# A change to a kernel

A Trainium2 kernel in raw Bass. Each change is traced through the code before it is run; then its result is given, and at the end why.

## The inputs

The reference program's inputs, by name, type and shape:

~~~text
L0_attn_x: float32 [4, 512, 512]
L0_attn_Wq: float32 [512, 2048]
L0_attn_Wk: float32 [512, 2048]
L0_attn_Wv: float32 [512, 2048]
L0_attn_Wa: float32 [512, 2048]
L0_attn_ba: float32 [2048]
L0_attn_Wb: float32 [512, 16]
L0_attn_bb: float32 [16]
L0_attn_Wg: float32 [512, 2048]
L0_attn_Wo: float32 [2048, 512]
L0_attn_cqw: float32 [2048, 1, 4]
L0_attn_cqb: float32 [2048]
L0_attn_ckw: float32 [2048, 1, 4]
L0_attn_ckb: float32 [2048]
L0_attn_cvw: float32 [2048, 1, 4]
L0_attn_cvb: float32 [2048]
L0_attn_ln_w: float32 [128]
L0_attn_ln_b: float32 [128]
L0_ffn_W_up: float32 [2048, 512]
L0_ffn_W_gate: float32 [2048, 512]
L0_ffn_W_down: float32 [512, 2048]
~~~

## The kernel

This version passes the check below. Parts that the changes do not touch are left out, as marked.

~~~python
import numpy as np
import concourse.bass as bass
from concourse import mybir
from contextlib import ExitStack
F32 = mybir.dt.float32
F32R = mybir.dt.float32r
ALU = mybir.AluOpType
ACT = mybir.ActivationFunctionType
AX = mybir.AxisListType
P = 128
B, S, HID = 4, 512, 512
NH, DV, KW = 16, 128, 4
E = 2048
HB = NH * B
CH = 32
NCH = S // CH
BL = 8
NBL = CH // BL
PAIRS = BL * (BL - 1) // 2
KT = HID // P
TOK = B * S
CT = B * CH
Z_MIN = -17.25
EPS = 1e-5
assert CT == P and DV == P
def fp32(ap):
    return ap.bitcast(F32)
class Mem:
    def __init__(self, nc, ctx, phase):
        self.nc, self.ctx, self.phase = nc, ctx, phase
    def sb(self, name, shape, dt=F32):
        return self.ctx.enter_context(self.nc.sbuf_tensor(f"{self.phase}_{name}", shape, dt))
    def ps(self, name):
        return self.ctx.enter_context(self.nc.psum_tensor(f"{self.phase}_{name}", [P, 512], F32))
    def sem(self, name):
        return self.ctx.enter_context(self.nc.semaphore(f"{self.phase}_{name}"))
def make_identity(nc, pool, ident, sem):
    nc.gpsimd.memset(ident[:, :], 0.0).then_inc(sem, 1)
    pool.wait_ge(sem, 1)
    nc.gpsimd.affine_select(out=ident[:, :], in_=ident[:, :], compare_op=ALU.not_equal, fill=1.0,
                            base=0, pattern=[[-1, P]], channel_multiplier=1).then_inc(sem, 1)
def projections(nc, x, w_mats, ba, wb, bb, conv_w, conv_b, scr):
    with ExitStack() as ctx:
        m = Mem(nc, ctx, "pa")
        ident = m.sb("ident", [P, P])
# ... lines 46 to 52 stand in the diff
        cv = [m.sb(f"cv{i}", [P, B, S]) for i in range(3)]
# ... lines 54 to 59 stand in the diff
        ba_sb = m.sb("ba_sb", [P, NH])
        bb_sb = m.sb("bb_sb", [NH, 1])
        beta = cv[0][0:NH, :, :]
        ps = [m.ps(f"ps{i}") for i in range(8)]
        s_const = m.sem("const")
        s_id = m.sem("id")
        s_x = [m.sem(f"x{i}") for i in range(4)]
        s_xt = m.sem("xt")
        s_xhi = m.sem("xhi")
        s_xlo = m.sem("xlo")
        s_wb = m.sem("wb")
        s_bp = m.sem("bp")
        s_beta = m.sem("beta")
        s_bst = m.sem("bst")
        s_bb = m.sem("bb")
        s_w = [m.sem(f"w{i}") for i in range(5)]
        s_whi = m.sem("whi")
        s_wlo = m.sem("wlo")
        s_mm = m.sem("mm")
        s_y = m.sem("y")
        s_zero = m.sem("zero")
        s_tap = m.sem("tap")
        s_silu = m.sem("silu")
        s_z = m.sem("z")
        s_exp = m.sem("exp")
        s_a = m.sem("a")
        s_ra = m.sem("ra")
        s_ng = m.sem("ng")
        s_g = m.sem("g")
        s_pr = m.sem("pr")
        s_vt = m.sem("vt")
        s_st = {n: m.sem(f"st_{n}") for n in ("q", "k", "ng", "vt", "A", "g", "r")}
        x_rows = x.rearrange("b (s p) d -> (b s) p d", p=P)
        NT = TOK // P
        w_dram = [w.rearrange("(k p) (h c) -> p h k c", p=P, c=P) for w in w_mats]
        st_dram = {n: scr[n].rearrange("n c h t -> c h n t") for n in outs}
        A, V, Q, K, G = range(5)
        YB = {V: 0, Q: 1, K: 0}
        CV = {V: 0, Q: 1, K: 2}
        PER_MAT = B
        TILES = 5 * PER_MAT
        bank = [ps[j % 5] for j in range(TILES)]
        N_PR = 21
# ... lines 103 to 114 stand in the diff
                    sp.dma_start(cbias[:, :, n], conv_b[n].rearrange("(h c) -> c h", c=P)).then_inc(s_const, 16)
# ... lines 116 to 124 stand in the diff
                             beta[:, b, :].rearrange("h (c t) -> h c t", t=CH)).then_inc(s_bst, 16)
            sp.wait_ge(s_bst, 16 * B)
            def weights(h):
                sp.wait_ge(s_wlo, 5 * h + 1)
                for mat in range(5):
                    sp.dma_start(w_in[:, mat, :, :], w_dram[mat][:, h, :, :]).then_inc(s_w[mat], 16)
            def head(h, first, left):
                if not first:
                    sp.wait_ge(s_st["ng"], 16 * h)
                sp.dma_start(outs["ng"][:, :, :, :].rearrange("p c b t -> p (c b t)"),
                             scr["beta"][h, :].partition_broadcast(P)).then_inc(s_bb, 16)
                def store(n):
                    sp.dma_start(st_dram[n][:, h, :, :], outs[n][:, :, :, :].rearrange("p n b t -> p n (b t)")).then_inc(s_st[n], 16)
                sp.wait_ge(s_ng, h + 1)
                store("ng")
                sp.wait_ge(s_pr, N_PR * (h + 1))
                store("A")
                for i in range(2):
                    sp.dma_start(scr["r"].rearrange("i n c h b k -> i c h n (b k)")[i, :, h, :, :],
                                 r_out[:, i, :, :, :].rearrange("p n b k -> p n (b k)")).then_inc(s_st["r"], 16)
                sp.wait_ge(s_vt, h + 1)
                store("vt")
                sp.wait_ge(s_silu, 3 * h + 2)
                store("q")
                if left >= 2:
                    weights(h + 2)
                sp.wait_ge(s_g, 4 * h + 8)
                store("g")
                sp.wait_ge(s_silu, 3 * h + 3)
                store("k")
            weights(1)
            head(0, True, NH - 1)
            with sp.Fori(1, NH - 2) as h:
                head(h, False, 2)
            head(NH - 2, False, 1)
            head(NH - 1, False, 0)
            for n in s_st:
                sp.wait_ge(s_st[n], (32 if n == "r" else 16) * NH)
# ... lines 163 to 169 stand in the diff
            at = lambda t, i: t[:, :, :].rearrange("p b (c n i) -> p i b c n", n=NBL, i=BL)[:, i]
            to = lambda t, i: t[:, :, :, :].rearrange("p c b (n i) -> p i b c n", i=BL)[:, i]
# ... lines 172 to 178 stand in the diff
                    n[0] += 1
                    ins.then_inc(s_pr, 1)
                    return n[0]
                def mul(out, in0, in1, after=None):
                    if after:
# ... lines 184 to 189 stand in the diff
                k = mul(to(tI, 1), to(tI, 2), at(av, 1), k)
                k = mul(to(tI, 0), to(tI, 1), at(av, 0), k)
                step(nc.gpsimd.memset(to(tI, mid), 1.0))
                step(nc.gpsimd.tensor_copy(to(tI, mid - 1), at(av, mid - 1)))
                pool.wait_ge(s_ra, h + 1)
                k = mul(to(tI, 6), at(ra, 4), at(ra, 5))
                k = mul(to(tI, 7), to(tI, 6), at(ra, 6), k)
                step(nc.gpsimd.tensor_copy(to(tI, 5), at(ra, 4)))
                if not first:
                    pool.wait_ge(s_st["A"], 16 * h)
                k = mul(to(tA, 1), at(ra, 3), at(ra, 2))
                step(nc.gpsimd.tensor_copy(to(tA, 2), at(ra, 3)))
                k = mul(to(tA, 0), to(tA, 1), at(ra, 1), k)
                step(nc.gpsimd.tensor_copy(to(tA, 4), at(av, 4)))
                k = mul(to(tA, 5), at(av, 4), at(av, 5))
                k = mul(to(tA, 6), to(tA, 5), at(av, 6), k)
                k = mul(to(tA, 7), to(tA, 6), at(av, 7), k)
                if not first:
                    pool.wait_ge(s_st["r"], 32 * h)
                mul(rv[:, 0, :, :, 1:], to(tA, 7)[:, :, :, :-1], to(tI, 0)[:, :, :, 1:], k)
                k = mul(rv[:, 0, :, 1:, 0:1], to(tA, 7)[:, :, :-1, NBL - 1:], to(tI, 0)[:, :, 1:, 0:1])
                for j in range(1, NBL):
                    before = rv[:, 1, :, :, j - 1:j] if j > 1 else rv[:, 0, :, :, 0:1]
                    k = mul(rv[:, 1, :, :, j:j + 1], before, rv[:, 0, :, :, j:j + 1], k)
                step(nc.gpsimd.tensor_copy(rv[:, 1, :, :, 0:1], rv[:, 0, :, :, 0:1]))
                assert n[0] == N_PR
            head(0, True)
            with pool.Fori(1, NH) as h:
                head(h, False)
        @block.scalar
# ... lines 220 to 237 stand in the diff
                def split(mat):
                    if more:
                        act.wait_ge(s_w[mat], 16 * h + 32)
                        act.wait_ge(s_mm, TILES * h + PER_MAT * (mat + 1))
                        split_hi(mat)
                def rows(mat):
                    if mat == V and not first:
                        act.wait_ge(s_tap, 12 * h)
                    if mat == K:
                        act.wait_ge(s_tap, 12 * h + KW)
                    for b in range(B):
                        act.wait_ge(s_mm, TILES * h + PER_MAT * mat + b + 1)
                        nc.scalar.activation(y[YB[mat]][:, b, KW - 1:], bank[PER_MAT * mat + b][:, :], ACT.Copy).then_inc(s_y, 1)
                    split(mat)
                def silu(mat, n=None):
                    act.wait_ge(s_tap, 12 * h + KW * (CV[mat] + 1))
                    src = cv[CV[mat]]
                    if n:
                        if not first:
                            act.wait_ge(s_st[n], 16 * h)
                        out = outs[n][:, :, :, :].rearrange("p c b t -> p b c t")
                        nc.scalar.activation(out, src[:, :, :].rearrange("p b (c t) -> p b c t", t=CH), ACT.Silu).then_inc(s_silu, 1)
                    else:
                        nc.scalar.activation(src[:, :, :], src[:, :, :], ACT.Silu).then_inc(s_silu, 1)
                act.wait_ge(s_z, 4 * h + 4)
                if not first:
                    act.wait_ge(s_pr, N_PR * h)
                    act.wait_ge(s_ng, h)
                nc.scalar.activation(ra[:, :, :], av[:, :, :], ACT.Exp, scale=-1.0).then_inc(s_exp, 1)
                act.wait_ge(s_exp, h + 1)
                nc.scalar.activation(av[:, :, :], av[:, :, :], ACT.Sigmoid).then_inc(s_a, 1)
                split(A)
                rows(V)
                rows(Q)
                silu(V)
                rows(K)
                silu(Q, "q")
                if not first:
                    act.wait_ge(s_st["g"], 16 * h)
                for b in range(B):
                    act.wait_ge(s_mm, TILES * h + PER_MAT * G + b + 1)
                    nc.scalar.activation(outs["g"][:, :, b, :], bank[PER_MAT * G + b][:, :].rearrange("p (c t) -> p c t", t=CH), ACT.Sigmoid).then_inc(s_g, 1)
                split(G)
                silu(K, "k")
            head(0, True, True)
            with act.Fori(1, NH - 1) as h:
                head(h, False, True)
            head(NH - 1, False, False)
        @block.tensor
# ... lines 287 to 297 stand in the diff
                passes = [(w_hi, x_hi), (w_hi, x_lo), (w_lo, x_hi)]
                for k in range(KT):
                    for n, (w, xx) in enumerate(passes):
                        last = nc.tensor.matmul(out, w[:, mat, k, :], xx[:, k, b * S:(b + 1) * S],
                                                start=(k == 0 and n == 0), stop=(k == KT - 1 and n == 2))
# ... lines 303 to 309 stand in the diff
                    pe.wait_ge(s_wlo, 5 * h + mat + 2)
                    for b in range(B):
                        j = PER_MAT * mat + b
                        before = j - 5
                        if before < 0 and j == 0:
                            if not first:
                                pe.wait_ge(s_y, 12 * h)
                        elif before < 0:
                            pe.wait_ge(s_g, 4 * h + j)
                        elif before < PER_MAT:
                            pe.wait_ge(s_z, 4 * h + before + 1)
                        else:
                            pe.wait_ge(s_y, 12 * h + before - PER_MAT + 1)
                        product(bank[j][:, :], mat, b).then_inc(s_mm, 1)
            head(0, True)
            with pe.Fori(1, NH) as h:
                head(h, False)
        @block.vector
# ... lines 328 to 342 stand in the diff
            dve.wait_ge(s_bst, 16 * B)
            tile = lambda t, b: t[:, b, :].rearrange("p (c t) -> p c t", t=CH)
            def scaled_v(h):
                dve.wait_ge(s_silu, 3 * h + 1)
                dve.wait_ge(s_pr, N_PR * (h + 1))
                for b in range(B):
                    out = outs["vt"][:, :, b, :]
                    last = nc.vector.scalar_tensor_tensor(out=out, in0=tile(cv[CV[V]], b), scalar=float(DV) ** 0.5, in1=out,
                                                          op0=ALU.mult, op1=ALU.mult)
                last.then_inc(s_vt, 1)
            def head(h, first, more):
                def split(mat):
                    if more:
                        dve.wait_ge(s_whi, 5 * h + mat + 7)
                        split_lo(mat)
                def taps_of(mat):
                    n = CV[mat]
                    dve.wait_ge(s_y, 12 * h + 4 * n + 4)
                    if not first:
                        dve.wait_ge(s_silu, 3 * h)
                        dve.wait_ge(s_vt, h)
                    if mat == V:
                        dve.wait_ge(s_zero, 3)
                    yy, out = y[YB[mat]], cv[n][:, :, :]
                    tap = lambda k: taps[:, bass.ds(h, 1), n, k:k + 1].rearrange("p a k -> p (a k)")
                    bias = cbias[:, bass.ds(h, 1), n:n + 1].rearrange("p a k -> p (a k)")
                    nc.vector.tensor_scalar(out, yy[:, :, KW - 1:], tap(KW - 1), bias, ALU.mult, ALU.add).then_inc(s_tap, 1)
                    for k in range(KW - 1):
                        dve.wait_ge(s_tap, 12 * h + KW * n + k + 1)
                        nc.vector.scalar_tensor_tensor(out=out, in0=yy[:, :, k:k + S], scalar=tap(k), in1=out,
                                                       op0=ALU.mult, op1=ALU.add).then_inc(s_tap, 1)
                    split(mat)
                for b in range(B):
                    dve.wait_ge(s_mm, TILES * h + PER_MAT * A + b + 1)
                    nc.vector.tensor_scalar(av[:, b, :], bank[PER_MAT * A + b][:, :], ba_sb[:, bass.ds(h, 1)], Z_MIN,
                                            ALU.add, ALU.max).then_inc(s_z, 1)
                dve.wait_ge(s_exp, h + 1)
                nc.vector.tensor_scalar(ra[:, :, :], ra[:, :, :], 1.0, None, ALU.add).then_inc(s_ra, 1)
                dve.wait_ge(s_ra, h + 1)
                dve.wait_ge(s_bb, 16 * h + 16)
                for b in range(B):
                    out = outs["ng"][:, :, b, :]
                    last = nc.vector.scalar_tensor_tensor(out=out, in0=tile(ra, b), scalar=-1.0 / DV, in1=out,
                                                          op0=ALU.mult, op1=ALU.mult)
                last.then_inc(s_ng, 1)
                split(A)
                taps_of(V)
                taps_of(Q)
                scaled_v(h)
                taps_of(K)
                split(G)
            head(0, True, True)
            with dve.Fori(1, NH - 1) as h:
                head(h, False, True)
            head(NH - 1, False, False)
def weight_views(mats):
    return [mats[0].rearrange("(n p) d -> p n d", p=P), mats[1].rearrange("(n p) d -> p n d", p=P),
            mats[2].rearrange("(n p) (m d) -> p n m d", p=P, d=HID)]
def weight_piece(views, i, j):
    return views[i][:, 4 * j:4 * j + 4, :] if i < 2 else views[i][:, j, :, :]
def recurrence(nc, scr, mats, part):
    GR = HB // 4
    off = [sum(BL - 1 - i for i in range(j)) for j in range(BL)]
    HALF, QUART = HB // 2, HB // 4
    with ExitStack() as ctx:
        m = Mem(nc, ctx, "pb")
        kq = [m.sb(f"kq{i}", [P, 2, HB, CH]) for i in range(2)]
        ng = m.sb("ng", [P, HB, CH])
        rr = [m.sb(f"rr{i}", [P, 2, HB, NBL]) for i in range(2)]
        vt = m.sb("vt", [P, HB, CH])
        W = m.sb("W", [P, HB, CH])
        O = [m.sb(f"O{i}", [P, HB, CH]) for i in range(2)]
        X = m.sb("X", [P, HB, CH])
        XT = m.sb("XT", [P, GR, P])
        KTr = m.sb("KT", [P, GR, P])
        Gm = m.sb("Gm", [P, GR, 2, 4, CH])
        mask = m.sb("mask", [P, 2, 4, CH])
        crow = m.sb("crow", [P, HALF, P])
        UT = m.sb("UT", [P, HB, P])
        gst = m.sb("gst", [CH, 2, 512])
# ... lines 423 to 425 left out
        ident = m.sb("ident", [P, P])
        warm = m.sb("warm", [P, 512], mybir.dt.bfloat16)
        ps = [m.ps(f"ps{i}") for i in range(8)]
        psT, psD, wx = ps[0:2], ps[2:6], ps[6:8]
# ... lines 430 to 448 left out
        s_w = m.sem("w")
        s_x = [m.sem(f"x{i}") for i in range(2)]
# ... lines 451 to 487 left out
        def _(sp):
# ... lines 489 to 502 left out
            def compact(c):
# ... lines 504 to 506 left out
                with nc.allow_non_contiguous_dma(reason="compaction to the pairs, once per chunk"):
# ... lines 508 to 523 left out
            def cycle(c, p, kind):
                at, at_d = T_START + T_CH * c, D_START + D_CH * c
                if kind != FIRST:
                    sp.wait_ge(s_x[1], solved(c - 1, 3))
# ... lines 528 to 544 left out
                sp.wait_ge(s_w, 2 * c + 2)
                load(vt[:, :, :], "vt", c + 1, s_vl)
                sp.wait_ge(s_gc, 16 * (BL - 1) * (c + 2))
                sp.wait_ge(s_x[1], solved(c, 0))
# ... lines 549 to 554 left out
                sp.wait_ge(s_x[1], solved(c, 1))
# ... lines 556 to 566 left out
                sp.wait_ge(s_x[1], solved(c, 2))
# ... lines 568 to 604 left out
        def _(pool):
            tt = nc.gpsimd.tensor_tensor
            make_identity(nc, pool, ident, s_id)
# ... lines 608 to 610 left out
            for hf in range(2):
                nc.gpsimd.memset(X[:, HALF * hf:HALF * (hf + 1), :], 0.0).then_inc(s_x[hf], 2)
# ... lines 613 to 696 left out
        def _(act):
            def copy_t(at, j, out, by=1):
                act.wait_ge(s_tp, at + j + 1)
                nc.scalar.activation(out, psT[j % 2][:, :].rearrange("p (g k) -> p g k", g=4), ACT.Copy).then_inc(s_te, by)
# ... lines 701 to 706 left out
            def copy_gram(at, t, j, c, fresh=False, by=1):
# ... lines 708 to 710 left out
                nc.scalar.activation(gst[:, j % 2, :], psT[t % 2][0:CH, :], ACT.Copy).then_inc(s_te, by)
            def copy_key(at, t, w, hf, j, by=1):
# ... lines 713 to 715 left out
                for a, steps in enumerate(window(w)):
                    part = slice(16 - (steps.stop - steps.start), 16)
                    last = nc.scalar.activation(Gm[:, g:g + 4, a, :, steps], src[:, :, 1 - a, :, part], ACT.Copy)
                last.then_inc(s_te, by)
            def copy_x(at, past, c, n, hf, between=None):
                act.wait_ge(s_x[hf], solved(c, n))
                nc.scalar.activation(X[:, HALF * hf:HALF * (hf + 1), BL * n:BL * (n + 1)], x_of[hf], ACT.Copy).then_inc(s_xc[hf], 1)
# ... lines 723 to 727 left out
            def cycle(c, lower, upper, p, kind):
# ... lines 729 to 762 left out
                nc.scalar.activation(ngx[:, :, :], ng[:, HALF:HB, CH // 2:CH], ACT.Copy).then_inc(s_ngx, 1)
# ... lines 764 to 784 left out
            for j in range(4):
                act.wait_ge(s_tp, 4 + j + 1)
                nc.scalar.activation(decay_rows[:, 4 * j:4 * j + 4, :], psT[j % 2][0:HB, :].rearrange("p (c v) -> p c v", c=4), ACT.Copy).then_inc(s_te, 1)
# ... lines 788 to 795 left out
        def _(pe):
# ... lines 797 to 806 left out
            def transposes(at, j, srcs, by=1):
                bank = bank_t(at, j)
                for q, src in enumerate(srcs):
                    last = nc.tensor.transpose(bank[:, q * P:(q + 1) * P], src, ident[:, :])
# ... lines 811 to 942 left out
            for j in range(NCH // 4):
                bank = bank_t(0, 4 + j)
                for q in range(4):
                    decays = all_decays[:, 4 * j + q, :].rearrange("p (h n) -> p h n", n=NBL)[:, :, NBL - 1]
                    last = nc.tensor.transpose(bank[0:HB, q * P:(q + 1) * P], decays, ident[:, :])
# ... lines 948 to 956 left out
        def _(dve):
# ... lines 958 to 971 left out
            def first_v(at, c, hf):
                dve.wait_ge(s_vl, 16 * c + 16)
                dve.wait_ge(s_de, at + D_S[4 * hf + 3] + 1 + 4)
                tt(w_of[hf], w_of[hf], vt[:, HALF * hf:HALF * (hf + 1), 0:BL], ALU.subtract).then_inc(s_w, 1)
            def solve(c, n, hf, early=0):
                k = turn(c, n, hf) + early
                if n == 0:
                    dve.wait_ge(s_w, 2 * c + hf + 1)
# ... lines 980 to 991 left out
                for t in range(BL - 1):
# ... lines 993 to 998 left out
                    for q, qs, hs in quarters:
                        dve.wait_ge(s_sv, 27 * k + 1 + 4 * t + q + 1)
                        done = s_sv if w > 1 else s_x[hf]
# ... lines 1002 to 1066 left out
def attention_out(nc, x, wo, ln_w, ln_b, scr, res, stat):
    with ExitStack() as ctx:
# ... lines 1069 to 1075 left out
        x_in = [m.sb(f"x_in{i}", [P, HID]) for i in range(2)]
# ... lines 1077 to 1083 left out
        ident = m.sb("ident", [P, P])
# ... lines 1085 to 1095 left out
        ps = [m.ps(f"ps{i}") for i in range(8)]
# ... lines 1097 to 1105 left out
        s_x = [m.sem(f"x{i}") for i in range(2)]
# ... lines 1107 to 1132 left out
        def _(sp):
# ... lines 1134 to 1136 left out
            def load_x(c, p):
                for b in range(B):
                    sp.dma_start(x_in[p][b * CH:(b + 1) * CH, :], x.rearrange("b (c t) d -> c b t d", t=CH)[c, b, :, :]).then_inc(s_x[p], 16)
            load(o_in[0], "o", 0, s_o[0])
            load(a_in[0], "A", 0, s_a[0])
# ... lines 1142 to 1149 left out
            load(a_in[0], "A", 2, s_a[0])
# ... lines 1151 to 1155 left out
            load(a_in[1], "A", 1, s_a[1])
# ... lines 1157 to 1163 left out
            load(a_in[1], "A", 3, s_a[1])
            sp.wait_ge(s_oa, 3)
            load(a_in[0], "A", 4, s_a[0])
            def loads(k, p, left):
# ... lines 1168 to 1176 left out
                if left >= 5:
                    sp.wait_ge(s_oa, k + 4)
                    load(a_in[1 - p], "A", k + 5, s_a[1 - p])
# ... lines 1180 to 1185 left out
        def _(pool):
            make_identity(nc, pool, ident, s_id)
# ... lines 1188 to 1204 left out
        def _(act):
            act.wait_ge(s_c, 33)
            def squares(c):
                act.wait_ge(s_mu, 2 * c + 2)
                for h in range(NH):
                    last = nc.scalar.activation(nrm[:, h, :], ps[h // 4][:, (h % 4) * P:(h % 4 + 1) * P], ACT.Square, bias=nmu[:, h:h + 1],
# ... lines 1211 to 1214 left out
            def affine(c, p, first=False):
                if not first:
                    act.wait_ge(s_lo, c - 1)
                for j in range(4):
                    act.wait_ge(s_b, 4 * c + j + 1)
                    nc.scalar.activation(four(og[p], j), ps[4 + j % 2][:, :], ACT.Identity, bias=lnb[:, 0:1], scale=lnw[:, 0:1]).then_inc(s_ev, 1)
            def normal(c):
                act.wait_ge(s_shift, c + 1)
                for j in range(2):
                    for h in range(4 * j, 4 * j + 4):
                        last = nc.scalar.activation(nrm[:, h, :], ps[j][:, (h % 4) * P:(h % 4 + 1) * P], ACT.Identity, bias=shift[:, h:h + 1],
                                                    scale=rstd[:, h:h + 1])
                    last.then_inc(s_na, 1)
            def high(c, p):
                act.wait_ge(s_gm, 4 * c + 4)
                act.wait_ge(s_p, c + 1)
                nc.scalar.activation(og_hi[p][:, :, :], og[p][:, :, :], ACT.Copy).then_inc(s_hi, 1)
            squares(0)
            normal(0)
            for h in range(NH):
                if h % 4 == 0:
                    act.wait_ge(s_wl[h // 4], 16)
                nc.scalar.activation(wo_hi[:, h, :], wo_in[h // 4][:, h % 4, :], ACT.Copy).then_inc(s_wh, 1)
# ... lines 1238 to 1259 left out
        def _(pe):
            pe.wait_ge(s_id, 2)
            def to_tokens(c, p, first=False):
                pe.wait_ge(s_oa, c + 1)
                for j in range(4):
                    if not first:
                        pe.wait_ge(s_na if j < 2 else s_nv, 2 * (c - 1) + j % 2 + 1)
                    for q in range(4):
                        last = nc.tensor.transpose(ps[j][:, q * P:(q + 1) * P], o_in[p][:, 4 * j + q, :], ident[:, :])
                    last.then_inc(s_t, 1)
            def to_channels(c, first=False):
                for j in range(4):
# ... lines 1272 to 1274 left out
                    for q in range(4):
                        last = nc.tensor.transpose(ps[4 + j % 2][:, q * P:(q + 1) * P], nrm[:, 4 * j + q, :], ident[:, :])
                    last.then_inc(s_b, 1)
            def product(c, p):
                pe.wait_ge(s_lo, c + 1)
                pe.wait_ge(s_res, c + 1)
                passes = [(og_hi[p], wo_hi), (og_hi[p], wo_lo), (og_lo, wo_hi)]
                for h in range(NH):
                    for n, (o, w) in enumerate(passes):
                        last = nc.tensor.matmul(ps[6 + p][:, :], o[:, h, :], w[:, h, :], start=(h == 0 and n == 0), stop=(h == NH - 1 and n == 2))
                last.then_inc(s_p, 1)
# ... lines 1286 to 1289 left out
            with pe.Fori(0, NCH // 2 - 1) as i:
                for p in range(2):
                    to_tokens(i * 2 + p + 2, p)
                    to_channels(i * 2 + p + 1)
                    product(i * 2 + p, p)
            to_channels(NCH - 1)
            product(NCH - 2, 0)
            product(NCH - 1, 1)
        @block.vector
        def _(dve):
            dve.wait_ge(s_c, 33)
            def means(c):
                for j in range(4):
                    dve.wait_ge(s_t, 4 * c + j + 1)
                    nc.vector.tensor_reduce(sums[:, 4 * j:4 * j + 4], ps[j][:, :].rearrange("p (h v) -> p h v", h=4), AX.X, ALU.add).then_inc(s_sum, 1)
# ... lines 1305 to 1307 left out
            def normal(c, first=False):
# ... lines 1309 to 1312 left out
                for j in range(2, 4):
                    for h in range(4 * j, 4 * j + 4):
                        last = nc.vector.tensor_scalar(nrm[:, h, :], ps[j][:, (h % 4) * P:(h % 4 + 1) * P], mu[:, h:h + 1], rstd[:, h:h + 1],
# ... lines 1316 to 1326 left out
            def residual(c, i, p):
                dve.wait_ge(s_p, c + 1 + 2)
                dve.wait_ge(s_x[p], 64 * i + 64)
                dve.wait_ge(s_st, c + 1)
                nc.vector.tensor_tensor(rs[:, :], ps[6 + p][:, :], x_in[p][:, :], ALU.add).then_inc(s_r, 1)
                dve.wait_ge(s_r, c + 1 + 2)
                nc.vector.bn_stats(bn[:, :], rs[:, :]).then_inc(s_bn, 1)
                nc.vector.tensor_tensor(res[:, bass.ds(c, 1), :], ps[6 + p][:, :].unsqueeze(1), x_in[p][:, :].unsqueeze(1), ALU.add).then_inc(s_res, 1)
# ... lines 1335 to 1369 left out
def ternary(nc, mats, tern, scales, part):
# ... lines 1371 to 1373 left out
    with ExitStack() as ctx:
        m = Mem(nc, ctx, "pd")
        w = [m.sb(f"w{i}", [P, NP, HID]) for i in range(2)]
        ident = m.sb("ident", [P, P])
# ... lines 1378 to 1381 left out
        ps = [m.ps(f"ps{i}") for i in range(8)]
        s_id = m.sem("id")
        s_w = [[m.sem(f"w{i}_{j}") for j in range(4)] for i in range(2)]
# ... lines 1385 to 1391 left out
        def _(sp):
            for i in range(3):
                for j in range(4):
                    if i == 2:
                        sp.wait_ge(s_tr, 4 * j + 4)
                    sp.dma_start(w[i % 2][:, 4 * j:4 * j + 4, :], weight_piece(views, i, j)).then_inc(s_w[i % 2][j], 16)
        @block.gpsimd
        def _(pool):
            make_identity(nc, pool, ident, s_id)
# ... lines 1401 to 1403 left out
        def _(act):
            act.wait_ge(s_id, 4)
            for i in range(3):
                for n in range(NP):
                    act.wait_ge(s_tr, NP * i + n + 1)
                    nc.scalar.activation(dest(tern, i, n), ps[2 + n % 4][:, :].rearrange("p (k e) -> p k e", k=4), ACT.Identity,
                                         bias=back[:, 0:1]).then_inc(s_ev, 1)
        @block.tensor
        def _(pe):
            pe.wait_ge(s_id, 3)
            pe.wait_ge(s_scale, 1)
            nc.tensor.matmul(ps[0][:, 0:3], ones[:, :], tot[:, :], start=True, stop=True).then_inc(s_scale, 1)
            for i in range(3):
                for n in range(NP):
# ... lines 1418 to 1421 left out
                    for k in range(4):
                        last = nc.tensor.transpose(ps[2 + n % 4][:, k * P:(k + 1) * P], w[i % 2][:, n, k * P:(k + 1) * P], ident[:, :])
                    last.then_inc(s_tr, 1)
        @block.vector
        def _(dve):
            nc.vector.tensor_reduce(tot[:, :], part[:, :, :], AX.X, ALU.add).then_inc(s_scale, 1)
            dve.wait_ge(s_scale, 2)
            nc.vector.tensor_scalar(scales[:, :], ps[0][:, 0:3], 1.0 / COUNT, 1e-8, ALU.mult, ALU.add).then_inc(s_scale, 1)
# ... lines 1430 to 1432 left out
            for i in range(3):
                for j in range(4):
                    ww = w[i % 2][:, 4 * j:4 * j + 4, :].rearrange("p n d -> p (n d)")
                    dve.wait_ge(s_w[i % 2][j], 16 * (i // 2 + 1))
# ... lines 1437 to 1444 left out
def feed_forward(nc, tern, scales, res, stat, out):
    EB = E // 512
    with ExitStack() as ctx:
        m = Mem(nc, ctx, "pe")
        ident = m.sb("ident", [P, P])
# ... lines 1450 to 1453 left out
        xT_hi = [m.sb(f"xT_hi{i}", [P, KT, P], F32R) for i in range(2)]
        xT_lo = [m.sb(f"xT_lo{i}", [P, KT, P], F32R) for i in range(2)]
# ... lines 1456 to 1464 left out
        ps = [m.ps(f"ps{i}") for i in range(8)]
# ... lines 1466 to 1470 left out
        s_xt = m.sem("xt")
# ... lines 1472 to 1500 left out
        def _(pool):
            make_identity(nc, pool, ident, s_id)
# ... lines 1503 to 1505 left out
        def split_hi(act, out, bank):
            return nc.scalar.activation(out[:, :, :], bank[:, :].rearrange("p (k t) -> p k t", k=4), ACT.Copy)
        @block.scalar
        def _(act):
            act.wait_ge(s_c, 1)
            nc.scalar.activation(std[:, :], stat[:, :, 1], ACT.Sqrt, bias=eps[:, 0:1]).then_inc(s_sd, 1)
            def x_hi(c, p):
                act.wait_ge(s_xt, c + 1)
                split_hi(act, xT_hi[p], ps[7]).then_inc(s_xh, 1)
            def silu(c, e):
                act.wait_ge(s_ug, EB * c + e + 1)
                nc.scalar.activation(sil[e % 2][:, :], ps[2 * (e % 2)][:, :], ACT.Silu, scale=scales[:, 0:1]).then_inc(s_si, 1)
            def h_hi(c, e):
                act.wait_ge(s_ht, EB * c + e + 1)
                split_hi(act, hT_hi[e % 2], ps[4 + e % 2]).then_inc(s_hh, 1)
# ... lines 1521 to 1523 left out
            def chunk(c, p, more, first=False):
# ... lines 1525 to 1533 left out
                if more:
                    x_hi(c + 1, 1 - p)
                h_hi(c, 3)
            x_hi(0, 0)
# ... lines 1538 to 1544 left out
        def _(pe):
            pe.wait_ge(s_id, 2)
            def x_tp(c, p, first=False):
# ... lines 1548 to 1550 left out
                for k in range(KT):
                    last = nc.tensor.transpose(ps[7][:, k * P:(k + 1) * P], x1s[p][:, k * P:(k + 1) * P], ident[:, :])
                last.then_inc(s_xt, 1)
            def up_gate(c, p, e):
                pe.wait_ge(s_xl, c + 1)
                pe.wait_ge(s_h, EB * c + e + (2 - 1))
                for n in range(2):
                    for k in range(KT):
                        for q, xx in enumerate((xT_hi[p], xT_lo[p])):
                            last = nc.tensor.matmul(ps[2 * (e % 2) + n][:, :], xx[:, k, :], tern[n][:, k, e * 512:(e + 1) * 512],
                                                    start=(k == 0 and q == 0), stop=(k == KT - 1 and q == 1))
                last.then_inc(s_ug, 1)
            def h_t(c, e):
                pe.wait_ge(s_h, EB * c + e + 1 + 2)
                pe.wait_ge(s_hl, EB * c + e + 1)
                for k in range(4):
                    last = nc.tensor.transpose(ps[4 + e % 2][:, k * P:(k + 1) * P], hid[e % 2][:, k * P:(k + 1) * P], ident[:, :])
                last.then_inc(s_ht, 1)
            def down(c, e, first=False):
# ... lines 1570 to 1572 left out
                for k in range(4):
                    for q, hh in enumerate((hT_hi[e % 2], hT_lo[e % 2])):
                        last = nc.tensor.matmul(ps[6][:, :], hh[:, k, :], tern[2][:, 4 * e + k, :],
# ... lines 1576 to 1601 left out
        def _(dve):
# ... lines 1603 to 1611 left out
            def x_lo(c, p):
                dve.wait_ge(s_xh, c + 1)
                nc.vector.tensor_tensor(xT_lo[p][:, :, :], ps[7][:, :].rearrange("p (k t) -> p k t", k=4), fp32(xT_hi[p][:, :, :]), ALU.subtract).then_inc(s_xl, 1)
            def hidden(c, e):
                dve.wait_ge(s_si, EB * c + e + 1)
                nc.vector.scalar_tensor_tensor(out=hid[e % 2][:, :], in0=ps[2 * (e % 2) + 1][:, :], scalar=scales[:, 1:2], in1=sil[e % 2][:, :],
                                               op0=ALU.mult, op1=ALU.mult).then_inc(s_h, 1)
            def h_lo(c, e):
                dve.wait_ge(s_hh, EB * c + e + 1)
                nc.vector.tensor_tensor(hT_lo[e % 2][:, :, :], ps[4 + e % 2][:, :].rearrange("p (k t) -> p k t", k=4), fp32(hT_hi[e % 2][:, :, :]), ALU.subtract).then_inc(s_hl, 1)
            def output(c, i, p):
# ... lines 1623 to 1625 left out
                nc.vector.scalar_tensor_tensor(out=ys[p][:, :], in0=ps[6][:, :], scalar=scales[:, 2:3], in1=x1s[p][:, :],
# ... lines 1627 to 1633 left out
            def chunk(c, i, p, more, first=False):
# ... lines 1635 to 1650 left out
                if more:
                    x_lo(c + 1, 1 - p)
# ... lines 1653 to 1661 left out
            x_lo(0, 0)
# ... lines 1663 to 1670 left out
def layer(nc, x, Wq, Wk, Wv, Wa, ba, Wb, bb, Wg, Wo, cqw, cqb, ckw, ckb, cvw, cvb, ln_w, ln_b, W_up, W_gate, W_down, out):
    scr = {n: nc.dram_tensor(f"scratch_{n}", (NCH, P, NH, CT), F32, kind="Internal").ap() for n in ("q", "k", "ng", "vt", "A", "g", "o")}
# ... lines 1673 to 1678 left out
    with ExitStack() as ctx:
# ... lines 1680 to 1685 left out
        tern = [m.sb("t_up", [P, KT, E], F32R), m.sb("t_gate", [P, KT, E], F32R), m.sb("t_down", [P, E // P, HID], F32R)]
# ... lines 1687 to 1707 left out
~~~

## The check

Each version is built for the chip and then run in the instruction-level simulator with its race detector on. The run must end, and the outputs must be finite and agree with the reference within bounds. A version can fail by a data race, a semaphore race, a deadlock, NaN or inf, wrong values, a read of memory that it has not written, or a refusal by the build. The simulator fills memory that was never written with NaN and refuses most reads of bytes that still belong to an earlier tile.

## Change 1, to the kernel above

~~~diff
--- before.py
+++ after.py
@@ -46,7 +46,6 @@
         x_hi = m.sb("x_hi", [P, KT, TOK], F32R)
         x_lo = m.sb("x_lo", [P, KT, TOK], F32R)
         w_in = m.sb("w_in", [P, 5, KT, P])
-        x_in = w_in[:, 1:5, :, :]
         w_hi = m.sb("w_hi", [P, 5, KT, P], F32R)
         w_lo = m.sb("w_lo", [P, 5, KT, P], F32R)
         y = [m.sb(f"y{i}", [P, B, KW - 1 + S]) for i in range(2)]
@@ -54,6 +53,7 @@
         av = m.sb("av", [P, B, S])
         ra = m.sb("ra", [P, B, S])
         outs = {n: m.sb(f"o_{n}", [P, NCH, B, CH]) for n in ("q", "k", "ng", "vt", "A", "g")}
+        x_in = [outs[n][:, :, :, :].rearrange("p n b t -> p (n b t)").rearrange("p (i k d) -> p i k d", i=4, k=KT) for n in ("q", "k", "A", "g")]
         r_out = m.sb("r_out", [P, 2, NCH, B, NBL])
         taps = m.sb("taps", [P, NH, 3, KW])
         cbias = m.sb("cbias", [P, NH, 3])
@@ -103,12 +103,12 @@
         block = ctx.enter_context(nc.Block())
         @block.sync
         def _(sp):
-            for i in range(NT):
-                if i >= 4:
-                    sp.wait_ge(s_xt, i - 3)
-                sp.dma_start(x_in[:, i % 4, :, :], x_rows[i, :, :].rearrange("p (k d) -> p k d", k=KT)).then_inc(s_x[i % 4], 16)
+            for j in range(4):
+                sp.dma_start(x_in[j].rearrange("p i k d -> p i (k d)"), x_rows[4 * j:4 * j + 4, :, :].rearrange("i p d -> p i d")).then_inc(s_x[j], 16)
             sp.wait_ge(s_zero, 1)
-            sp.dma_start(w_in[:, 0, :, 0:NH], wb.rearrange("(k p) h -> p k h", p=P)).then_inc(s_wb, 16)
+            sp.dma_start(w_in[:, G, :, 0:NH], wb.rearrange("(k p) h -> p k h", p=P)).then_inc(s_wb, 16)
+            for mat in range(G):
+                sp.dma_start(w_in[:, mat, :, :], w_dram[mat][:, 0, :, :]).then_inc(s_w[mat], 16)
             with nc.allow_non_contiguous_dma(reason="small constants, channels on the partitions"):
                 for n in range(3):
                     sp.dma_start(taps[:, :, n, :], conv_w[n].rearrange("(h c) o k -> c h (o k)", c=P)).then_inc(s_const, 16)
@@ -116,9 +116,7 @@
                 sp.dma_start(ba_sb[:, :], ba.rearrange("(h c) -> c h", c=P)).then_inc(s_const, 16)
                 sp.dma_start(bb_sb[:, :], bb.rearrange("(h o) -> h o", o=1)).then_inc(s_const, 16)
             sp.wait_ge(s_wlo, 1)
-            sp.wait_ge(s_xt, NT)
-            for mat in range(5):
-                sp.dma_start(w_in[:, mat, :, :], w_dram[mat][:, 0, :, :]).then_inc(s_w[mat], 16)
+            sp.dma_start(w_in[:, G, :, :], w_dram[G][:, 0, :, :]).then_inc(s_w[G], 16)
             sp.wait_ge(s_beta, B)
             for b in range(B):
                 sp.dma_start(scr["beta"].rearrange("h (c b t) -> h b c t", b=B, t=CH)[:, b, :, :],
@@ -163,7 +161,7 @@
         @block.gpsimd
         def _(pool):
             make_identity(nc, pool, ident, s_id)
-            nc.gpsimd.memset(w_in[:, 0, :, :], 0.0).then_inc(s_zero, 1)
+            nc.gpsimd.memset(w_in[:, G, :, :], 0.0).then_inc(s_zero, 1)
             for i in range(2):
                 nc.gpsimd.memset(y[i][:, :, 0:KW - 1], 0.0).then_inc(s_zero, 1)
             nc.gpsimd.memset(r_out[:, :, :, :, :], 0.0).then_inc(s_g, 4)
@@ -172,7 +170,6 @@
             tA, tI = outs["A"], outs["vt"]
             rv = r_out[:, :, :, :, :].rearrange("p i c b n -> p i b c n")
             mid = BL // 2
-            nc.gpsimd.memset(to(tA, mid - 1), 1.0)
             def head(h, first):
                 n = [0]
                 def step(ins):
@@ -184,6 +181,8 @@
                         pool.wait_ge(s_pr, N_PR * h + after)
                     return step(nc.gpsimd.tensor_tensor(out, in0, in1, ALU.mult))
                 pool.wait_ge(s_a, h + 1)
+                if first:
+                    nc.gpsimd.memset(to(tA, mid - 1), 1.0)
                 if not first:
                     pool.wait_ge(s_st["vt"], 16 * h)
                 k = mul(to(tI, 2), at(av, 3), at(av, 2))
@@ -220,18 +219,18 @@
         def _(act):
             for i in range(NT):
                 act.wait_ge(s_xt, i + 1)
-                nc.scalar.activation(x_hi[:, :, i * P:(i + 1) * P], ps[i % 4][:, :].rearrange("p (k t) -> p k t", k=KT), ACT.Copy).then_inc(s_xhi, 1)
+                nc.scalar.activation(x_hi[:, :, i * P:(i + 1) * P], ps[i % 8][:, :].rearrange("p (k t) -> p k t", k=KT), ACT.Copy).then_inc(s_xhi, 1)
             def split_hi(mat):
                 nc.scalar.activation(w_hi[:, mat, :, :], w_in[:, mat, :, :], ACT.Copy).then_inc(s_whi, 1)
             act.wait_ge(s_wb, 16)
-            split_hi(0)
+            split_hi(G)
             act.wait_ge(s_const, 128)
             for b in range(B):
                 act.wait_ge(s_bp, b + 1)
                 nc.scalar.activation(beta[:, b, :], ps[b][0:NH, :], ACT.Sigmoid, bias=bb_sb[:, 0:1]).then_inc(s_beta, 1)
             for mat in range(5):
                 act.wait_ge(s_w[mat], 16)
-                if mat == 0:
+                if mat == G:
                     act.wait_ge(s_bp, B)
                 split_hi(mat)
             def head(h, first, more):
@@ -287,11 +286,11 @@
         def _(pe):
             pe.wait_ge(s_id, 2)
             for i in range(NT):
-                pe.wait_ge(s_x[i % 4], 16 * (i // 4 + 1))
-                if i >= 4:
-                    pe.wait_ge(s_xlo, i - 3)
+                pe.wait_ge(s_x[i // 4], 16)
+                if i >= 8:
+                    pe.wait_ge(s_xlo, i - 7)
                 for k in range(KT):
-                    last = nc.tensor.transpose(ps[i % 4][:, k * P:(k + 1) * P], x_in[:, i % 4, k, :], ident[:, :])
+                    last = nc.tensor.transpose(ps[i % 8][:, k * P:(k + 1) * P], x_in[i // 4][:, i % 4, k, :], ident[:, :])
                 last.then_inc(s_xt, 1)
             pe.wait_ge(s_xlo, NT)
             def product(out, mat, b):
@@ -303,7 +302,7 @@
                 return last
             pe.wait_ge(s_wlo, 1)
             for b in range(B):
-                product(ps[b][:, :], 0, b).then_inc(s_bp, 1)
+                product(ps[b][:, :], G, b).then_inc(s_bp, 1)
             pe.wait_ge(s_beta, B)
             def head(h, first):
                 for mat in range(5):
@@ -328,15 +327,15 @@
         def _(dve):
             for i in range(NT):
                 dve.wait_ge(s_xhi, i + 1)
-                nc.vector.tensor_tensor(x_lo[:, :, i * P:(i + 1) * P], ps[i % 4][:, :].rearrange("p (k t) -> p k t", k=KT),
+                nc.vector.tensor_tensor(x_lo[:, :, i * P:(i + 1) * P], ps[i % 8][:, :].rearrange("p (k t) -> p k t", k=KT),
                                         fp32(x_hi[:, :, i * P:(i + 1) * P]), ALU.subtract).then_inc(s_xlo, 1)
             def split_lo(mat):
                 nc.vector.tensor_tensor(w_lo[:, mat, :, :], w_in[:, mat, :, :], fp32(w_hi[:, mat, :, :]), ALU.subtract).then_inc(s_wlo, 1)
             dve.wait_ge(s_whi, 1)
-            split_lo(0)
+            split_lo(G)
             for mat in range(5):
                 dve.wait_ge(s_whi, 2 + mat)
-                if mat == 0:
+                if mat == G:
                     dve.wait_ge(s_bp, B)
                 split_lo(mat)
             dve.wait_ge(s_const, 128)
~~~

### Trace

1. Hunks in order.
   - `x_in` stops being a view of `w_in[:, 1:5]`. It becomes four views, one per buffer `outs["q"]`, `["k"]`, `["A"]`, `["g"]`.
   - sp: sixteen x loads become four, one per `s_x[j]`. The `s_xt` waits go. `wb` lands in `w_in[:, G, :, 0:NH]`. Mats 0..3 are loaded early, and mat G after `s_wlo` 1.
   - Pool: the zero memset moves to `w_in[:, G]`. The 1.0 memset of `to(tA, 3)` moves behind `s_a` in head 0.
   - ScalarE: banks `ps[i % 8]`, `split_hi(G)` first, and the `s_bp` wait at `mat == G`.
   - TensorE: `s_x[i // 4]` at 16, `s_xlo` at `i - 7` from i = 8, and the beta product from slot G.
   - VectorE: banks `ps[i % 8]`, `split_lo(G)` first, and the `s_bp` wait at `mat == G`.

2. Shapes of the new views. `outs[n]` is [128, 16, 4, 32], so 2048 elements per partition. "(i k d)" with i=4 and k=4 gives d=128. The load destination is [128, 4, 512]. The source `x_rows[4j:4j+4]` is [4, 128, 512], permuted to [128, 4, 512] with a contiguous last dimension. Partition is dim 0 on the SBUF side, as the Trainium skill's DMA page demands. The outermost size is 128, and each run is 2 KiB. For tile i=13 the transpose reads `x_in[3][:, 1, k, :]`, which holds row block 4*3+1 = 13. The data match. Dtype is F32 throughout. `outs` is defined on the line before `x_in`, `G` is bound before the block bodies run, and no SBUF allocation is added.

3. Are the x loads complete before they are read? Each `s_x[j]` receives exactly one +16 and PE waits 16. For i = 0..3 it is `s_x[0]`, and for i = 12..15 `s_x[3]`. A full 16 means all data landed, and no two DMAs share a semaphore here.

4. PSUM rotation. Tiles 0..7 take banks 0..7 unwaited, all fresh. i=8 takes bank 0 and waits `s_xlo` 1, which is VectorE's read of tile 0. That read itself followed `s_xhi` 1, ScalarE's read of the same bank. i=15 takes bank 7 and waits 8, which is tile 7. The two readers of one bank stay apart through `dve.wait_ge(s_xhi, i + 1)`, but can VectorE on tile i meet ScalarE on tile i+8? PE writes tile i+8 only after `s_xlo` i+1, and ScalarE waits `s_xt` i+9. No collision is open.

5. Banks after the transposes. PE does `pe.wait_ge(s_xlo, NT)` before any product, so every bank is drained. The beta products use ps[0..3], and `pe.wait_ge(s_beta, B)` precedes head 0. Bank 4, newly used by tiles 4 and 12, is covered by the same NT wait before j=4.

6. Slot G of `w_in`. Pool memsets it with `s_zero` +1 as the first of three increments on that FIFO engine. sp waits 1, then loads `wb` into columns 0..15; columns 16..127 stay zero. ScalarE waits `s_wb` 16 and does `split_hi(G)`. VectorE waits `s_whi` 1 and does `split_lo(G)`, giving `s_wlo` 1. sp waits `s_wlo` 1 before overwriting slot G. The ScalarE read is before that too, since VectorE waited on it. The write after read is ordered.

7. Can mats 0..3 be loaded that early? Their slots were x staging before; now nothing writes or reads them before these DMAs, since the memset touches only slot G. Each `s_w[mat]` gets 16, and ScalarE waits 16 before `split_hi(mat)`. The next load is `weights(1)` behind `s_wlo` 5+1 = 6, after all five second-round splits. `s_w[mat]` then goes to 32, matching `16 * h + 32` at h=0.

8. Does splitting mats 0..3 disturb the beta products? Those read `w_hi[:, G]` and `w_lo[:, G]`; the splits write slots 0..3. The slot that conflicts is G, and both engines wait `s_bp` 4 at `mat == G`. VectorE's first read of `w_hi[G]` ended at `s_wlo` 1, before PE could raise `s_bp`, so ScalarE's rewrite is clear of it as well. Counts: `s_whi` 1, then 2..6 for mats 0..4; VectorE waits 2+mat. `s_wlo` 2..6 meets PE's `5 * h + mat + 2` at h=0. At h=0, VectorE's `5*0 + mat + 7` is 7 for mat 0, unchanged.

9. Deadlock through the new order? sp: the x loads are unconditional; `s_zero` 1 needs only the identity work and one memset on Pool; `wb`, four weights and eight constants follow; then `s_wlo` 1. That needs `s_wb` plus the transposes, all fed by earlier sp work. `s_const` reaches 8*16 = 128 without waiting on `s_wlo`. `s_w[G]` follows `s_wlo` 1, and `s_bp` 4 depends on neither. The chain is acyclic. The old `s_xt` NT wait guarded x slots in `w_in` that no longer hold x.

10. The reuse of `outs`, the riskiest part. Who writes q, k, A and g after the x transposes?
   - q and k: ScalarE in `silu`, after it waited `s_xt` 16 in its prologue.
   - g: ScalarE on the same queue, after the same wait.
   - A: Pool. Formerly its 1.0 memset ran at start, which would now collide with the x DMA. It stands after `pool.wait_ge(s_a, h + 1)`. `s_a` comes from ScalarE's Sigmoid, after its `s_xt` waits, and the transposes had waited for the DMA of `x_in[2]`. Both the DMA write and the PE reads are before the memset.

   "ng" and "vt" carry no x, so sp's early beta broadcast into "ng" meets nothing.

11. Is slot 3 of A right in every head, with x leftovers gone? Head 0 writes tA slots 1, 2, 0, 4, 5, 6, 7 through the muls and copies and slot 3 by the memset, so all eight are covered. Later heads rewrite the other seven and leave 3 at 1.0. The memset has no increment. `store("A")` waits `s_pr` 21, whose increments come from later Pool instructions. The Trainium skill calls the GPSIMD queue strict FIFO per Q7 core and says an instruction completes only when all eight cores are done. Each core therefore finishes its memset share before its share of the last step. No Pool instruction reads slot 3, so no cross-core read arises. `N_PR` stays 21, because the memset does not go through `step`.

12. Values: the beta product still uses the `wb` columns with zero padding, and only the slot index changed, consistently in `split_hi`, `split_lo` and `product`. `beta` in `cv[0]` is not touched.

13. Weighing: no hunk leaves an open order, count or operand. The riskiest new access is Pool's 1.0 memset into `outs["A"]` over staged x, closed by `pool.wait_ge(s_a, h + 1)`. Next is the slot-G reload, closed by `sp.wait_ge(s_wlo, 1)`. The forecast is that the version passes; the residual risk lies in how the builder takes the chained views.

Verdict before the run: it passes the check (chance of passing: 92 in 100).

### Result

The version passed the check. It also gave the right result on a Trainium2 chip.

## Why change 1 passed

A near version failed with a data race:

~~~text
RaceCondition: Single-core race (core 0)
WRITE(pa_o_A) without proper synchronization with prior op WRITE(pa_o_A) which is Pool instruction #12, but this WRITE is only synchronized with Pool instructions through #4. The current op is SDMA packets on HWDGE queue of SP (qSPDynamicHW) engines 0,1,2,3,4,5,6,7,8,9,10,11,12,13,14,15 (#2 on engine 0).
Prior Instruction I-224 :  PL Memset out=[dt.float32@pa_o_A_set+3:[[2048, 128], [32, 4], [128, 16], [8, 4]]] mode=Const constant=1065353216 
[cut]
~~~

From that version to this one:

~~~diff
--- before.py
+++ after.py
@@ -171,5 +171,4 @@
             rv = r_out[:, :, :, :, :].rearrange("p i c b n -> p i b c n")
             mid = BL // 2
-            nc.gpsimd.memset(to(tA, mid - 1), 1.0)
             def head(h, first):
                 n = [0]
@@ -183,4 +182,6 @@
                     return step(nc.gpsimd.tensor_tensor(out, in0, in1, ALU.mult))
                 pool.wait_ge(s_a, h + 1)
+                if first:
+                    nc.gpsimd.memset(to(tA, mid - 1), 1.0)
                 if not first:
                     pool.wait_ge(s_st["vt"], 16 * h)
~~~

The change stages x in `outs["q"]`, `["k"]`, `["A"]` and `["g"]`, so a write that once touched an idle buffer can now meet the x DMA. The near version kept `nc.gpsimd.memset(to(tA, mid - 1), 1.0)` in Pool's prologue, where no wait ties it to the load of `x_in[2]`.

The message names `pa_o_A`. The prior op is a Pool memset with constant 1065353216, which is 1.0, at offset 3. The current op is an SP HWDGE write. The printed code has one DMA that writes `outs["A"]`, `sp.dma_start(x_in[j]...)` at j = 2. On a chip either write could land last. The memset could put 1.0 into x before the transpose, or x could overwrite the constant that no later head rewrites (both not run).

This version places the memset after `pool.wait_ge(s_a, h + 1)` in head 0. `s_a` 1 comes from ScalarE's Sigmoid. ScalarE's prologue has waited `s_xt` up to 16, and PE transposed `x_in[2]` only after `pe.wait_ge(s_x[i // 4], 16)`. So both the DMA write and the PE reads are finished.

The rule comes from two sources. The message demands synchronization between the two writes. The Trainium skill's DMA page says that only the full increment of 16 means that all data landed.

The trace in hindsight. The forecast was right. Step 10 decided it: it named the memset of A over staged x and closed it with `s_a`, the very pair of the near version's message.

Step 9 is false where it says "`s_bp` 4 depends on neither". The beta products follow `pe.wait_ge(s_wlo, 1)`, so `s_bp` 4 depends on `s_wlo` 1. It does not depend on `s_w[G]`, so the chain still has no cycle.

Step 7 is false for slot 0 where it says "Their slots were x staging before". The old `x_in` was `w_in[:, 1:5, :, :]`, so slots 1 to 3 staged x, while slot 0 held the zeros and `wb`. The conclusion stands, because the new code moves both to slot G.

The residual doubt about "how the builder takes the chained views" is settled, since the version built, passed and gave the right result on a chip.

To carry over. When a buffer is borrowed as a staging area for an early DMA, find every one-time initialisation of that buffer in the prologues. Check that each one that overlaps the staged bytes and must outlast them waits, through a chain of semaphores, for both the DMA and the last read of the staged data.
